# Semaphore waits tidied in the Q/K evacuation and in the output-finish step of a group-norm attention kernel

A Trainium2 kernel in raw Bass, reviewed for correctness before it was run.

## The reference

~~~python
import numpy as np
import jax
import jax.numpy as jnp
def _softmax(x, axis=-1):
    return jax.nn.softmax(x, axis=axis)
def _gelu(x):
    return jax.nn.gelu(x, approximate=True)
def _silu(x):
    return jax.nn.silu(x)
def _sigmoid(x):
    return jax.nn.sigmoid(x)
def _layernorm(x, axis=-1, eps=1e-5):
    m = jnp.mean(x, axis=axis, keepdims=True)
    v = jnp.var(x, axis=axis, keepdims=True)
    return (x - m) / jnp.sqrt(v + eps)
def _scatter_add(tgt, idx, src, axis=0):
    return tgt.at[idx].add(src)
def _segment_sum(src, seg, n):
    return jax.ops.segment_sum(src, seg, n)
kernel_name = 'mk_conv_seq_d1_conv_nchw512_372756'
def setup_inputs(seed: int = 0):
    np.random.seed(seed)
    _w = jnp.asarray
    def _rec_inputs():
        import jax
        import jax.numpy as jnp
        _gk = jax.random.key(seed)
        x = 7.22e-05 + 1 * jax.random.normal(jax.random.fold_in(_gk, 1), (16, 512, 32, 32), jnp.float32)
        return x
    x = _rec_inputs()
    def _L0_conv_setup():
        import jax, jax.numpy as jnp
        import numpy as np
        NUM_GROUPS = 32
        EPS = 1e-06
        NUM_HEADS = 8
        def group_norm32(x, gamma, beta):
            b, c, h, w = x.shape
            xf = x.astype(jnp.float32).reshape(b, NUM_GROUPS, -1)
            mean = xf.mean(axis=-1, keepdims=True)
            var = xf.var(axis=-1, keepdims=True)
            xn = ((xf - mean) * jax.lax.rsqrt(var + EPS)).reshape(b, c, h, w)
            xn = xn * gamma[None, :, None, None] + beta[None, :, None, None]
            return xn.astype(x.dtype)
        key = jax.random.key(seed)
        ks = jax.random.split(key, 4)
        b, c, h, w = (16, 512, 32, 32)
        x = jax.random.normal(ks[0], (b, c, h, w), dtype=jnp.float32)
        w_qkv = jax.random.normal(ks[1], (3 * c, c), dtype=jnp.float32) * (1.0 / np.sqrt(c))
        b_qkv = jnp.zeros((3 * c,), dtype=jnp.float32)
        w_proj = jax.random.normal(ks[2], (c, c), dtype=jnp.float32) * (1.0 / np.sqrt(c))
        b_proj = jnp.zeros((c,), dtype=jnp.float32)
        gamma = jnp.ones((c,), dtype=jnp.float32)
        beta = jnp.zeros((c,), dtype=jnp.float32)
        return {'x': x, 'w_qkv': w_qkv, 'b_qkv': b_qkv, 'w_proj': w_proj, 'b_proj': b_proj, 'gamma': gamma, 'beta': beta}
    _L0_conv_all = _L0_conv_setup()
    _L0_conv_in = {k: v for k, v in _L0_conv_all.items() if k in ('w_qkv', 'b_qkv', 'w_proj', 'b_proj', 'gamma', 'beta', )}
    del _L0_conv_all
    return {
        "x": x,
        "L0_conv_w_qkv": _L0_conv_in["w_qkv"],
        "L0_conv_b_qkv": _L0_conv_in["b_qkv"],
        "L0_conv_w_proj": _L0_conv_in["w_proj"],
        "L0_conv_b_proj": _L0_conv_in["b_proj"],
        "L0_conv_gamma": _L0_conv_in["gamma"],
        "L0_conv_beta": _L0_conv_in["beta"],
    }
def reference(x, L0_conv_w_qkv, L0_conv_b_qkv, L0_conv_w_proj, L0_conv_b_proj, L0_conv_gamma, L0_conv_beta):
    import jax
    import jax.numpy as jnp
    def _L0_conv_ref(x, w_qkv, b_qkv, w_proj, b_proj, gamma, beta):
        import jax, jax.numpy as jnp
        import numpy as np
        NUM_GROUPS = 32
        EPS = 1e-06
        NUM_HEADS = 8
        def group_norm32(x, gamma, beta):
            b, c, h, w = x.shape
            xf = x.astype(jnp.float32).reshape(b, NUM_GROUPS, -1)
            mean = xf.mean(axis=-1, keepdims=True)
            var = xf.var(axis=-1, keepdims=True)
            xn = ((xf - mean) * jax.lax.rsqrt(var + EPS)).reshape(b, c, h, w)
            xn = xn * gamma[None, :, None, None] + beta[None, :, None, None]
            return xn.astype(x.dtype)
        b, c, h, w = x.shape
        H = NUM_HEADS
        d = c // H
        n = h * w
        x_norm = group_norm32(x, gamma, beta)
        qkv = jnp.einsum('oc,bchw->bohw', w_qkv, x_norm) + b_qkv[None, :, None, None]
        q, k, v = jnp.split(qkv, 3, axis=1)
        q = q.reshape(b, H, d, n)
        k = k.reshape(b, H, d, n)
        v = v.reshape(b, H, d, n)
        scale = d ** (-0.5)
        attn = jnp.einsum('bhdn,bhdm->bhnm', q, k) * scale
        attn = jax.nn.softmax(attn, axis=-1)
        out = jnp.einsum('bhnm,bhdm->bhdn', attn, v).reshape(b, c, h, w)
        proj = jnp.einsum('oc,bchw->bohw', w_proj, out) + b_proj[None, :, None, None]
        return x + proj
    def _gn(v, G=32, eps=1e-5):
        B_, C_, H_, W_ = v.shape
        g = v.reshape(B_, G, C_ // G, H_, W_)
        m = jnp.mean(g, axis=(2, 3, 4), keepdims=True)
        s = jnp.var(g, axis=(2, 3, 4), keepdims=True)
        return ((g - m) / jnp.sqrt(s + eps)).reshape(v.shape)
    def _ln_c(v, eps=1e-6):
        m = jnp.mean(v, axis=1, keepdims=True)
        s = jnp.var(v, axis=1, keepdims=True)
        return (v - m) / jnp.sqrt(s + eps)
    def _ln_t(v, eps=1e-5):
        m = jnp.mean(v, axis=-1, keepdims=True)
        s = jnp.var(v, axis=-1, keepdims=True)
        return (v - m) / jnp.sqrt(s + eps)
    def _to_tokens(v):
        B_, C_, H_, W_ = v.shape
        return v.reshape(B_, C_, H_ * W_).transpose(0, 2, 1)
    def _from_tokens(t, like):
        B_, C_, H_, W_ = like.shape
        return t.transpose(0, 2, 1).reshape(B_, C_, H_, W_)
    x = _L0_conv_ref(x, L0_conv_w_qkv, L0_conv_b_qkv, L0_conv_w_proj, L0_conv_b_proj, L0_conv_gamma, L0_conv_beta)
    return x
_drawn_inputs = setup_inputs
def setup_inputs(seed=0):
    import zlib
    import numpy as np
    out = dict(_drawn_inputs(seed))
    spreads = {'L0_conv_b_qkv': (0.0, 0.1),
     'L0_conv_b_proj': (0.0, 0.1),
     'L0_conv_gamma': (1.0, 0.2),
     'L0_conv_beta': (0.0, 0.1)}
    factors = {}
    for name, (base, spread) in spreads.items():
        noise = np.random.default_rng([zlib.crc32(name.encode()), seed]).standard_normal(out[name].shape)
        drawn = base * np.exp(spread * noise) if base else spread * noise
        out[name] = jnp.asarray(drawn.astype(out[name].dtype))
    for name, factor in factors.items():
        out[name] = (out[name] * factor).astype(out[name].dtype)
    return out
~~~

## The kernel before

This version passed the check below.

Parts that the change does not touch are left out, as marked.

~~~python
import math
from contextlib import ExitStack
import concourse.bass as bass
from concourse import mybir
F32 = mybir.dt.float32
F32R = mybir.dt.float32r
F16 = mybir.dt.float16
BF16 = mybir.dt.bfloat16
ALU = mybir.AluOpType
ACT = mybir.ActivationFunctionType
AX = mybir.AxisListType
P = 128
BANK = 512
HEADS = 8
GROUPS = 32
EPS = 1e-6
W_UNIT = 256.0
X_UNIT = 32.0
V_UNIT = 1.0 / 256.0
P_UNIT = 16.0
def groupnorm_attention(
    nc: bass.Bass,
# ... lines 23 to 30 left out
):
    BATCH, C, HI, WI = x.shape
    N = HI * WI
    D = C // HEADS
    CT = C // P
    NT = N // P
    HALVES = N // BANK
    GSIZE = C // GROUPS
    PAIRS = HEADS // 2
    HSTEPS = HALVES * NT
    PSTEPS = 2 * HSTEPS
    STEPS = HEADS * HSTEPS
    WT = 4 * CT
# ... lines 44 to 48 left out
    with ExitStack() as ctx:
        def sb(name, shape, dt):
            return ctx.enter_context(nc.sbuf_tensor(name, shape, dt))
        def sem(name):
            return ctx.enter_context(nc.semaphore(name))
# ... lines 54 to 61 left out
        VW = 2 * D + 1
        vb = sb("vb", [P, 2, NT, 2, VW], F16)
        RING = 4
# ... lines 65 to 98 left out
        def bank(name):
            return ctx.enter_context(nc.psum_tensor(name, [P, BANK], F32))
        S = [bank("S0"), bank("S1")]
        M = [bank("M0"), bank("M1")]
        O = [bank("O0"), bank("O1")]
        G = [bank("G0"), bank("G1")]
# ... lines 105 to 118 left out
        xs_done, xhi_done, xh_ready = sem("xs_done"), sem("xhi_done"), sem("xh_ready")
        qk_mm, qk_evac, k_hi, qk_split, q_lo = (
            sem(n) for n in ("qk_mm", "qk_evac", "k_hi", "qk_split", "q_lo"))
        v_mm, v_hi, v_ready = sem("v_mm"), sem("v_hi"), sem("v_ready")
        max_mm, reduced, mx_neg, mx_hi, mx_cast, mx_tr, mx_ready = (
# ... lines 124 to 128 left out
        y_mm, y_evac = sem("y_mm"), sem("y_evac")
        y_stored = [sem("y_stored0"), sem("y_stored1")]
        TILE_ORDER = [*range(2 * CT, 3 * CT), *range(2 * CT), *range(3 * CT, 4 * CT)]
        def counts(eng, b):
# ... lines 133 to 144 left out
        QK_STEPS = 3
        OT_AT = 4 * QK_STEPS
        V_AT = OT_AT + HALVES
        Y_AT = V_AT + NT
        MX_TR_AT = NT + 1
        block = ctx.enter_context(nc.Block())
        @block.sync
        def _(sp):
# ... lines 153 to 158 left out
            def load_w(i):
                t = TILE_ORDER[i]
                if i >= 4:
                    sp.wait_ge(s_wg, 2 * (i - 4) + 2)
                src = wqkv_d[t] if t < 3 * CT else wproj_d[t - 3 * CT]
                sp.dma_start(w_nat[:, i % 4, :], src).then_inc(s_w[i % 4], 16)
            for i in range(4):
# ... lines 166 to 170 left out
            def store(at, last_b):
                for t in range(CT):
                    wait(sp, y_evac, at(2 * CT, -2 * CT + 2 * t + 2))
                    sp.dma_start(out_d[last_b, t], yb[:, t % 2, :]).then_inc(y_stored[t % 2], 16)
            def batch(b, first=False, last=False):
                at = counts(sp, b)
# ... lines 177 to 187 left out
            for i in range(2):
                sp.wait_ge(y_stored[i], 16 * BATCH * CT // 2)
        @block.tensor
        def _(pe):
# ... lines 192 to 225 left out
            def max_transpose(at, head):
                row = 0 if head % 2 else D
                wait(pe, mx_cast, at(HEADS, head + 1))
                dst = M[0][row:row + 2 * NT, 0:P // 2].bitcast(BF16)
# ... lines 230 to 271 left out
                mm.then_inc(y_mm, 1)
            pe.wait_ge(s_const, 1)
            for i in range(WT):
                if i == CT:
                    pe.wait_ge(s_diag, 1)
                    for j in range(2 * CT):
                        mm = nc.tensor.matmul(M[j // CT][:, (j % CT) * P:(j % CT + 1) * P], ones32[:, :],
                                              diag[:, j, :], start=True, stop=True)
                    mm.then_inc(s_rows, 1)
                pe.wait_ge(s_wlo, i + 1)
                if i >= 2:
                    pe.wait_ge(s_wtev_hi, i - 1)
                    pe.wait_ge(s_wtev_lo, i - 1)
                for dst, src in ((S[i % 2], phi), (G[i % 2], plo)):
                    for k in range(CT):
                        mm = nc.tensor.transpose(dst[:, 0:C // 2].bitcast(F16)[:, k * P:(k + 1) * P], src[:, i % RING, k * P:(k + 1) * P],
                                                 ident16[:, :])
                mm.then_inc(s_wtr, 1)
            at = counts(pe, 0)
            mean_matmul(at, 0)
            var_matmul(at, 0)
            pe.wait_ge(s_wtev_hi, WT)
            pe.wait_ge(s_wtev_lo, WT)
            pe.wait_ge(xh_ready, CT)
            for group in range(4):
                wait(pe, qk_evac, group - 1)
                project_qk(at, 0, group, 0, parts=1)
            for mt in range(NT):
                if mt % 4 == 0:
                    pe.wait_ge(qk_evac, 3 + mt // 4)
                project_v(at, 0, mt)
            pe.wait_ge(qk_split, 4)
            pe.wait_ge(q_lo, 2)
            pe.wait_ge(var_read, 1)
            for t in range(NT):
                max_tiles(at, 0, t)
            max_transpose(at, 0)
            scores(at, 0)
            scores(at, 1)
            def batch(b, first=False, last=False):
                at = counts(pe, b)
                for p in range(PAIRS):
                    has_next = not (last and p == PAIRS - 1)
                    has_prev = not (first and p == 0)
                    for t in range(PSTEPS):
                        s = PSTEPS * p + t
                        head, u = s // HSTEPS, s % HSTEPS
                        more = has_next or head < HEADS - 1
                        if s + 2 < STEPS or not last:
                            scores(at, s + 2)
                        if t == 0:
                            wait(pe, v_ready, at(2 * PAIRS, 2 * p + 2))
                        if u == 0 and more:
                            if (head + 1) % 2 == 0:
                                wait(pe, qk_split, at(4 * PAIRS, 4 * (p + 1) + 4))
                                wait(pe, q_lo, at(2 * PAIRS, 2 * (p + 1) + 2))
                            if p == 2 and t == HSTEPS and not last:
                                wait(pe, var_read, at(1, 2))
                        if u < NT and more:
                            max_tiles(at, head + 1, u)
                        if u == MX_TR_AT and more:
                            max_transpose(at, head + 1)
                        if t < OT_AT and has_next:
                            group, part = t // QK_STEPS, t % QK_STEPS
                            if part == 0:
                                if group >= 2:
                                    wait(pe, qk_evac, at(4 * PAIRS, 4 * (p + 1) + group - 1))
                                elif p == 1 and not first:
                                    wait(pe, y_evac, at(2 * CT, -1 + group))
                                else:
                                    wait(pe, v_ready, at(2 * PAIRS, 2 * p + group + 1))
                                if group == 0 and p == PAIRS - 1:
                                    wait(pe, xh_ready, at(CT, 2 * CT))
                            project_qk(at, p + 1, group, part)
                        if OT_AT <= t < V_AT and has_prev:
                            half = t - OT_AT
                            if has_next:
                                wait(pe, qk_evac, at(4 * PAIRS, 4 * (p + 1) + 3 + half))
                            else:
                                wait(pe, v_ready, at(2 * PAIRS, 2 * p + half + 1))
                            transpose_outputs(at, p - 1, half)
                        if V_AT <= t < Y_AT and has_next:
                            mt = t - V_AT
                            if mt % 4 == 0:
                                if has_prev:
                                    wait(pe, ot_ready, at(2 * PAIRS, 2 * (p - 1) + mt // 4 + 1))
                                else:
                                    wait(pe, qk_evac, at(4 * PAIRS, 4 * (p + 1) + 3 + mt // 4))
                            project_v(at, p + 1, mt)
                        if Y_AT <= t < Y_AT + 2 * CT and p == 0 and not first:
                            i = t - Y_AT
                            if i < 2:
                                wait(pe, v_ready, at(2 * PAIRS, 2 + i + 1))
                            else:
                                wait(pe, y_evac, at(2 * CT, -2 * CT + i - 1))
                            if i < 2:
                                wait(pe, ot_ready, at(2 * PAIRS, 0))
                            project_out(i)
                        if p == 2 and t == NT + 2 and not last:
                            wait(pe, reduced, at(STEPS, HSTEPS * (head + 1) + HSTEPS))
                            mean_matmul(at, 1)
                        if p == 2 and t == NT + 5 and not last:
                            var_matmul(at, 1)
                        values(at, s)
            batch(0, first=True)
            with pe.Fori(1, BATCH - 1) as b:
                batch(b)
            batch(BATCH - 1, last=True)
            at = counts(pe, BATCH)
            for half in range(HALVES):
                pe.wait_ge(ot_ready, 2 * PAIRS * BATCH - 4 + half + 1)
                transpose_outputs(at, -1, half)
            for i in range(2 * CT):
                if i < 2:
                    pe.wait_ge(ot_ready, 2 * PAIRS * BATCH)
                else:
                    pe.wait_ge(y_evac, 2 * CT * (BATCH - 1) + i - 1)
                project_out(i)
        @block.scalar
        def _(act):
            def evac_qk(at, pair, group):
                t = pair % PAIRS + PAIRS * (group // 2)
                n = 4 * pair + group
                wait(act, qk_mm, at(4 * PAIRS, n + 1))
                wait(act, qk_split, at(4 * PAIRS, n - 1))
                if group < 2:
                    wait(act, q_lo, at(2 * PAIRS, 2 * pair - (0 if group == 0 else 0)))
                else:
                    wait(act, q_lo, at(2 * PAIRS, 2 * pair + group - 1))
                nc.scalar.activation(qk32[:, group % 2, :], G[group % 2][:, :], ACT.Identity,
                                     bias=bias[:, t:t + 1], scale=osc[:, t:t + 1]).then_inc(qk_evac, 1)
            def evac_v(at, pair, i):
                wait(act, v_mm, at(2 * PAIRS, 2 * pair + i + 1))
                wait(act, pv_mm, at(STEPS, PSTEPS * (pair - 1)))
                dst = vb[:, pair % 2, 4 * i:4 * i + 4, :, 0:D]
                src = G[i][:, :].rearrange("p (m h d) -> p m h d", m=4, h=2)
                nc.scalar.mul(dst, src, V_UNIT).then_inc(v_hi, 1)
            def evac_ot(at, pair, half):
                wait(act, ot_mm, at(2 * PAIRS, 2 * pair + half + 1))
                if pair == 0:
                    wait(act, y_mm, at(2 * CT, 0))
                nc.scalar.copy(oT[:, 0, pair % PAIRS, half * BANK:(half + 1) * BANK], G[half][:, :]).then_inc(ot_hi, 1)
            for i in range(WT):
                t = TILE_ORDER[i]
                act.wait_ge(s_wg, 2 * i + 1)
                if i >= 1:
                    act.wait_ge(s_n2, i)
                nc.scalar.activation(scrap2, xs[:, i % 2, 0:C], ACT.Square, accum_out=n2[:, t:t + 1]).then_inc(s_n2, 1)
                act.wait_ge(s_f, i + 1)
                if i >= 2:
                    act.wait_ge(s_wlo, i - 1)
                nc.scalar.activation(w_scaled[:, i % 2, :], xs[:, i % 2, 0:C], ACT.Copy,
                                     scale=fsc[:, t:t + 1]).then_inc(s_wsc, 1)
                act.wait_ge(s_wsc, i + 1)
                if i >= RING:
                    act.wait_ge(s_wtr, i - RING + 1)
                nc.scalar.copy(phi[:, i % RING, :], w_scaled[:, i % 2, :]).then_inc(s_whi, 1)
                act.wait_ge(s_wtr, i + 1)
                src = S[i % 2][:, 0:C // 2].bitcast(F16).rearrange("p (k n) -> p k n", k=CT)
                nc.scalar.copy(wT[:, 0, :, t * P:(t + 1) * P], src).then_inc(s_wtev_hi, 1)
            at = counts(act, 0)
            for group in range(4):
                evac_qk(at, 0, group)
            evac_v(at, 0, 0)
            evac_v(at, 0, 1)
            def batch(b, first=False, last=False):
                at = counts(act, b)
                for p in range(PAIRS):
                    has_next = not (last and p == PAIRS - 1)
                    has_prev = not (first and p == 0)
                    for t in range(PSTEPS):
                        s = PSTEPS * p + t
                        wait(act, scores_mm, at(STEPS, s + 1))
                        wait(act, pv_mm, at(STEPS, s + 1 - RING))
                        for dst in (phi, p32):
                            e = nc.scalar.activation(dst[:, s % RING, :], S[s % 2][:, :], ACT.Exp,
                                                     bias=math.log(P_UNIT), scale=float(D) ** -0.5)
                        e.then_inc(exp_done, 1)
                        f = t - 2
                        if 0 <= f < OT_AT and f % QK_STEPS == QK_STEPS - 1 and has_next:
                            evac_qk(at, p + 1, f // QK_STEPS)
                        if OT_AT <= f < V_AT and has_prev:
                            evac_ot(at, p - 1, f - OT_AT)
                        if f in (V_AT + 3, V_AT + 7) and has_next:
                            evac_v(at, p + 1, (f - V_AT) // 4)
            batch(0, first=True)
            with act.Fori(1, BATCH - 1) as b:
                batch(b)
            batch(BATCH - 1, last=True)
            at = counts(act, BATCH)
            evac_ot(at, -1, 0)
            evac_ot(at, -1, 1)
        @block.vector
        def _(dve):
            fold = [0]
            def link(ins):
                fold[0] += 1
                ins.then_inc(s_fold, 1)
                dve.wait_ge(s_fold, fold[0])
            LINKS = 8
            def group_stats(at, n):
                for t in range(CT):
                    wait(dve, x_loaded[t], at(16, 16 * n + 16))
                    for half in range(2):
                        last = nc.vector.bn_stats(bnst[:, t, half, :], xin[:, t, half * BANK:(half + 1) * BANK])
                last.then_inc(bn_done, 1)
                wait(dve, bn_done, at(1, n + 1))
                nc.vector.memset(carrier[:, :], 0.0)
                for t in range(CT):
                    last = nc.vector.bn_aggr(mv[:, t, :], bnst[:, t, :, :].rearrange("p a b -> p (a b)"))
                last.then_inc(stats_done, 1)
            def gn_wait(at, n, i):
                wait(dve, gn_link, at(LINKS, LINKS * n + i))
            def group_deviation(at, n):
                wait(dve, mean_mm, at(1, n + 1))
                nc.vector.tensor_copy(gn[:, GMEAN, :], M[1][:, 0:CT]).then_inc(gn_link, 1)
                gn_wait(at, n, 1)
                nc.vector.tensor_tensor(gn[:, DEV, :], mv[:, :, 0], gn[:, GMEAN, :], ALU.subtract).then_inc(gn_link, 1)
                gn_wait(at, n, 2)
                nc.vector.tensor_tensor(gn[:, SQ, :], gn[:, DEV, :], gn[:, DEV, :], ALU.mult).then_inc(gn_link, 1)
                gn_wait(at, n, 3)
                nc.vector.tensor_tensor(gn[:, VARC, :], gn[:, SQ, :], mv[:, :, 1], ALU.add).then_inc(dev_done, 1)
            def group_rstd(at, n):
                wait(dve, var_mm, at(1, n + 1))
                nc.vector.tensor_scalar(gn[:, VAR, :], M[1][:, 0:CT], EPS, None, ALU.add).then_inc(var_read, 1)
                wait(dve, var_read, at(1, n + 1))
                wait(dve, powered, at(1, n + 1))
                nc.vector.tensor_tensor(gn[:, RS1, :], gn[:, RS0, :], gn[:, RS0, :], ALU.mult).then_inc(gn_link, 1)
                gn_wait(at, n, 4)
                nc.vector.tensor_tensor(gn[:, RS2, :], gn[:, RS1, :], gn[:, VAR, :], ALU.mult).then_inc(gn_link, 1)
                gn_wait(at, n, 5)
                nc.vector.tensor_scalar(gn[:, RS3, :], gn[:, RS2, :], -0.5 * X_UNIT, 1.5 * X_UNIT,
                                        ALU.mult, ALU.add).then_inc(gn_link, 1)
                gn_wait(at, n, 6)
                nc.vector.tensor_tensor(gn[:, RSTD, :], gn[:, RS0, :], gn[:, RS3, :], ALU.mult).then_inc(gn_link, 1)
                gn_wait(at, n, 7)
                nc.vector.tensor_copy(gn[:, SQ, :], gn[:, RSTD, :]).then_inc(gn_link, 1)
                gn_wait(at, n, 8)
            def normalise(at, n, t):
                if t < 2:
                    wait(dve, y_stored[t], at(32, 32 * (n - 1)))
                wait(dve, xh_ready, at(CT, CT * n + t - 1))
                nc.vector.tensor_scalar(xs[:, t % 2, :], xin[:, t, :], gn[:, GMEAN, t:t + 1], gn[:, RSTD, t:t + 1],
                                        ALU.subtract, ALU.mult).then_inc(xs_done, 1)
                wait(dve, xs_done, at(CT, CT * n + t + 1))
                nc.vector.tensor_copy(xh[:, 0, t, :], xs[:, t % 2, :]).then_inc(xhi_done, 1)
                wait(dve, xhi_done, at(CT, CT * n + t + 1))
                nc.vector.tensor_tensor(xh[:, 1, t, :], xs[:, t % 2, :], xh[:, 0, t, :], ALU.subtract).then_inc(xh_ready, 1)
            def split_qk(at, pair, group):
                par, half = pair % 2, group % 2
                cols = slice(half * BANK, (half + 1) * BANK)
                n = 4 * pair + group
                wait(dve, qk_evac, at(4 * PAIRS, n + 1))
                wait(dve, scores_mm, at(STEPS, PSTEPS * (pair - 1)))
                a, b = qk32[0:D, half, :], qk32[D:P, half, :]
                if group < 2:
                    nc.vector.tensor_copy(qk[0:D, par, 0, Q1, cols], a)
                    nc.vector.tensor_copy(qk[D:P, par, 0, Q1, cols], a)
                    nc.vector.tensor_copy(qk[0:D, par, 1, Q1, cols], b)
                    nc.vector.tensor_copy(qk[D:P, par, 1, Q1, cols], b).then_inc(qk_split, 1)
                else:
                    nc.vector.tensor_copy(qk[0:D, par, 0, K1, cols], a)
                    nc.vector.tensor_copy(qk[0:D, par, 0, K2, cols], a)
                    nc.vector.tensor_copy(qk[D:P, par, 1, K1, cols], b)
                    nc.vector.tensor_copy(qk[D:P, par, 1, K2, cols], b).then_inc(k_hi, 1)
                    wait(dve, k_hi, at(2 * PAIRS, 2 * pair + half + 1))
                    nc.vector.tensor_tensor(qk[D:P, par, 0, K1, cols], a, qk[0:D, par, 0, K1, cols].bitcast(F32),
                                            ALU.subtract)
                    nc.vector.tensor_tensor(qk[0:D, par, 1, K1, cols], b, qk[D:P, par, 1, K1, cols].bitcast(F32),
                                            ALU.subtract).then_inc(qk_split, 1)
            def split_v(at, pair, i):
                wait(dve, v_hi, at(2 * PAIRS, 2 * pair + i + 1))
                v = vb[:, pair % 2, 4 * i:4 * i + 4, :, :].rearrange("p m h c -> p (m h) c")
                src = G[i][:, :].rearrange("p (m d) -> p m d", d=D)
                nc.vector.scalar_tensor_tensor(out=v[:, :, D + 1:VW], in0=src, scalar=V_UNIT, in1=v[:, :, 0:D],
                                               op0=ALU.mult, op1=ALU.subtract).then_inc(v_ready, 1)
            def split_ot(at, pair, half):
                cols = slice(half * BANK, (half + 1) * BANK)
                wait(dve, ot_hi, at(2 * PAIRS, 2 * pair + half + 1))
                nc.vector.tensor_tensor(oT[:, 1, pair % PAIRS, cols], G[half][:, :], oT[:, 0, pair % PAIRS, cols],
                                        ALU.subtract).then_inc(ot_ready, 1)
            def reduce_tiles(at, head, t):
                if t == 0:
                    wait(dve, mx_neg, at(HEADS, head))
                for half in range(HALVES):
                    wait(dve, max_mm, at(STEPS, HSTEPS * head + 2 * t + half + 1))
                    nc.vector.reduce_max(mx2[:, t, half:half + 1], M[half][:, :], AX.X).then_inc(reduced, 1)
            def cast_maxima(at, head):
                wait(dve, reduced, at(STEPS, HSTEPS * head + HSTEPS))
                wait(dve, mx_tr, at(HEADS, head))
                nc.vector.tensor_reduce(nmx[:, :], mx2[:, :, :], AX.X, ALU.max, negate=True).then_inc(mx_neg, 1)
                wait(dve, mx_neg, at(HEADS, head + 1))
                nc.vector.tensor_copy(mxp[:, 0:NT], nmx[:, :]).then_inc(mx_hi, 1)
                wait(dve, mx_hi, at(HEADS, head + 1))
                nc.vector.tensor_tensor(mxp[:, NT:2 * NT], nmx[:, :], mxp[:, 0:NT], ALU.subtract).then_inc(mx_cast, 1)
            def place_maxima(at, head):
                par, hd = head // 2 % 2, head % 2
                row = 0 if hd else D
                wait(dve, mx_tr, at(HEADS, head + 1))
                src = M[0][row:row + 2 * NT, 0:P // 2].bitcast(BF16).unsqueeze(1).broadcast_to([2 * NT, NT, P])
                dst = qk[row:row + 2 * NT, par, hd, Q2, :].rearrange("p (t n) -> p t n", n=P)
                nc.vector.tensor_tensor(dst, src, mask[row:row + 2 * NT, :].unsqueeze(2).broadcast_to([2 * NT, NT, P]), ALU.mult).then_inc(mx_ready, 1)
            def outputs(at, head, half):
                par, hd = head // 2 % 2, head % 2
                n = 2 * head + half
                o = O[half][:, 0:4 * (D + 1)].rearrange("p (j c) -> p j c", c=D + 1)
                wait(dve, pv_mm, at(STEPS, NT * (n + 1)))
                wait(dve, o_evac, at(2 * HEADS, n))
                nc.vector.reciprocal(rec[:, :], o[:, :, D]).then_inc(o_rec, 1)
                wait(dve, o_rec, at(2 * HEADS, n + 1))
                wait(dve, ot_mm, at(2 * PAIRS, 2 * (head // 2 - 1)))
                nc.vector.tensor_tensor(on[:, par, 4 * half:4 * half + 4, hd * D:(hd + 1) * D], o[:, :, 0:D],
                                        rec[:, :].unsqueeze(2).broadcast_to([P, 4, D]), ALU.mult).then_inc(o_evac, 1)
            def finish(at, i):
                t, half = i // 2, i % 2
                cols = slice(half * BANK, (half + 1) * BANK)
                wait(dve, y_mm, at(2 * CT, -2 * CT + i + 1))
                if i == 0:
                    wait(dve, xh_ready, at(CT, 0))
                wait(dve, y_stored[t % 2], at(32, -32 + 16 * (t // 2)))
                nc.vector.scalar_tensor_tensor(out=yb[:, t % 2, cols], in0=G[half][:, :],
                                               scalar=osc[:, 3 * CT + t:3 * CT + t + 1], in1=xres[:, t, cols],
                                               op0=ALU.mult, op1=ALU.add).then_inc(y_evac, 1)
            def keep_residual(at, t):
                wait(dve, y_evac, at(2 * CT, 0))
                nc.vector.tensor_scalar(xres[:, t, :], xin[:, t, :], bias[:, 3 * CT + t:3 * CT + t + 1], None,
                                        ALU.add).then_inc(res_copied, 1)
            dve.wait_ge(s_row, 64)
            for i in range(WT):
                t = TILE_ORDER[i]
                row, brow = (gamma_r, beta_r) if t < 3 * CT else (vnorm_r, vbias_r)
                dve.wait_ge(s_w[i % 4], 16 * (i // 4 + 1))
                if i >= 2:
                    dve.wait_ge(s_wsc, i - 1)
                if i == 3 * CT:
                    dve.wait_ge(s_rowcp, 1)
                nc.vector.tensor_tensor(xs[:, i % 2, 0:C], w_nat[:, i % 4, :], row, ALU.mult).then_inc(s_wg, 1)
                dve.wait_ge(s_wg, 2 * i + 1)
                nc.vector.tensor_tensor_reduce(out=scrap, in0=w_nat[:, i % 4, :], in1=brow, scale=1.0, scalar=0.0,
                                               op0=ALU.mult, op1=ALU.add, accum_out=bsum[:, t:t + 1]).then_inc(s_wg, 1)
                dve.wait_ge(s_wg, 2 * i + 2)
                link(nc.vector.tensor_tensor(bias[:, t:t + 1], bsum[:, t:t + 1], bload[:, t:t + 1], ALU.add))
                dve.wait_ge(s_pow, i + 1)
                nc.vector.tensor_scalar(fsc[:, t:t + 1], rsc[:, t:t + 1], 1e15, W_UNIT, ALU.min, ALU.mult).then_inc(s_f, 1)
                dve.wait_ge(s_f, i + 1)
                link(nc.vector.reciprocal(rsc[:, t:t + 1], fsc[:, t:t + 1]))
                link(nc.vector.tensor_scalar(osc[:, t:t + 1], rsc[:, t:t + 1], 1.0 / X_UNIT, None, ALU.mult))
                if 2 * CT <= t < 3 * CT:
                    link(nc.vector.tensor_scalar(vsc[:, t - 2 * CT:t - 2 * CT + 1], rsc[:, t:t + 1],
                                                 W_UNIT, None, ALU.mult))
                if i == CT - 1:
                    dve.wait_ge(s_const, 1)
                    for j in range(2 * CT):
                        col = vsc[:, j:j + 1] if j < CT else bias[:, CT + j:CT + j + 1]
                        last = nc.vector.tensor_scalar(diag[:, j, :], ident32[:, :], col, None, ALU.mult)
                    last.then_inc(s_diag, 1)
                if i == CT:
                    dve.wait_ge(s_rows, 1)
                    nc.vector.tensor_copy(vnorm_r, M[0][:, :])
                    nc.vector.tensor_copy(vbias_r, M[1][:, :]).then_inc(s_rowcp, 1)
                dve.wait_ge(s_whi, i + 1)
                if i >= RING:
                    dve.wait_ge(s_wtr, i - RING + 1)
                nc.vector.tensor_tensor(plo[:, i % RING, :], w_scaled[:, i % 2, :], phi[:, i % RING, :],
                                        ALU.subtract).then_inc(s_wlo, 1)
                dve.wait_ge(s_wtr, i + 1)
                src = G[i % 2][:, 0:C // 2].bitcast(F16).rearrange("p (k n) -> p k n", k=CT)
                nc.vector.tensor_copy(wT[:, 1, :, t * P:(t + 1) * P], src).then_inc(s_wtev_lo, 1)
            at = counts(dve, 0)
            group_stats(at, 0)
            group_deviation(at, 0)
            group_rstd(at, 0)
            dve.wait_ge(s_wlo, WT)
            dve.wait_ge(s_wsc, WT)
            for t in range(CT):
                normalise(at, 0, t)
            for group in range(4):
                split_qk(at, 0, group)
            split_v(at, 0, 0)
            split_v(at, 0, 1)
            for t in range(NT):
                reduce_tiles(at, 0, t)
            cast_maxima(at, 0)
            place_maxima(at, 0)
            def batch(b, first=False, last=False):
                at = counts(dve, b)
                for p in range(PAIRS):
                    has_next = not (last and p == PAIRS - 1)
                    has_prev = not (first and p == 0)
                    for t in range(PSTEPS):
                        s = PSTEPS * p + t
                        head, u = s // HSTEPS, s % HSTEPS
                        more = has_next or head < HEADS - 1
                        if s % NT == 0 and (s > 0 or not first):
                            outputs(at, (s // NT - 1) // 2, (s // NT - 1) % 2)
                        if u < NT and more:
                            reduce_tiles(at, head + 1, u)
                        if u == NT and more:
                            cast_maxima(at, head + 1)
                        if u == NT + 1 and more:
                            place_maxima(at, head + 1)
                        f = t - 2
                        if 0 <= f < OT_AT and f % QK_STEPS == QK_STEPS - 1 and has_next:
                            split_qk(at, p + 1, f // QK_STEPS)
                        if OT_AT <= f < V_AT and has_prev:
                            split_ot(at, p - 1, f - OT_AT)
                        if f in (V_AT + 3, V_AT + 7) and has_next:
                            split_v(at, p + 1, (f - V_AT) // 4)
                        if Y_AT <= t - 1 < Y_AT + 2 * CT and p == 0 and not first:
                            finish(at, t - 1 - Y_AT)
                        if p == 1 and NT + 2 <= t < NT + 2 + CT:
                            keep_residual(at, t - NT - 2)
                        if not last:
                            if p == 1 and t == PSTEPS - NT:
                                group_stats(at, 1)
                            if p == 2 and t == NT + 3:
                                group_deviation(at, 1)
                            if p == 2 and t == NT + 6:
                                group_rstd(at, 1)
                            if p == 2 and t in (Y_AT + 1, Y_AT + 3, Y_AT + 5, Y_AT + 7):
                                if t == Y_AT + 1:
                                    wait(dve, v_mm, at(2 * PAIRS, 2 * PAIRS))
                                normalise(at, 1, (t - Y_AT - 1) // 2)
            batch(0, first=True)
            with dve.Fori(1, BATCH - 1) as b:
                batch(b)
            batch(BATCH - 1, last=True)
            at = counts(dve, BATCH)
            outputs(at, -1, 1)
            split_ot(at, -1, 0)
            split_ot(at, -1, 1)
            for i in range(2 * CT):
                finish(at, i)
        @block.gpsimd
        def _(pool):
            made = [0]
            def then(ins):
                made[0] += 1
                ins.then_inc(s_made, 1)
                pool.wait_ge(s_made, made[0])
            def constant(tile, value):
                then(nc.gpsimd.memset(tile, value))
            def select(tile, op, fill, base, pattern, mult):
                then(nc.gpsimd.affine_select(out=tile, in_=tile, compare_op=op, fill=fill, base=base,
                                             pattern=pattern, channel_multiplier=mult))
# ... lines 717 to 734 left out
            def split_q(at, pair, group):
# ... lines 736 to 739 left out
                nc.gpsimd.tensor_tensor(qk[D:P, par, 1, Q2, cols], qk32[D:P, group, :],
                                        qk[D:P, par, 1, Q1, cols].bitcast(F32), ALU.subtract).then_inc(q_lo, 1)
            for i in range(WT):
                t = TILE_ORDER[i]
# ... lines 744 to 751 left out
            split_q(at, 0, 1)
            pool.wait_ge(q_lo, 2)
            def batch(b, first=False, last=False):
                at = counts(pool, b)
                for p in range(PAIRS):
                    has_next = not (last and p == PAIRS - 1)
                    for t in range(PSTEPS):
# ... lines 759 to 765 left out
                        if has_next and f in (QK_STEPS - 1, 2 * QK_STEPS - 1):
                            wait(pool, plo_done, at(STEPS, s + 1))
                            split_q(at, p + 1, f // QK_STEPS)
                            wait(pool, q_lo, at(2 * PAIRS, 2 * (p + 1) + f // QK_STEPS + 1))
            batch(0, first=True)
            with pool.Fori(1, BATCH - 1) as b:
                batch(b)
            batch(BATCH - 1, last=True)
_INS = ["x", "L0_conv_w_qkv", "L0_conv_b_qkv", "L0_conv_w_proj", "L0_conv_b_proj", "L0_conv_gamma", "L0_conv_beta"]
def kernel(**inputs):
# ... lines 776 to 781 left out
    for name in _INS:
        a = _np.ascontiguousarray(inputs[name])
        arrays[f"in_{name}_dram"] = a
        args.append(nc.dram_tensor(f"in_{name}_dram", a.shape, _mybir.dt.from_np(a.dtype), kind="ExternalInput").ap())
    shape = _np.asarray(inputs["x"]).shape
    args.append(nc.dram_tensor("out_0_dram", shape, _mybir.dt.float32, kind="ExternalOutput").ap())
# ... lines 788 to 791 left out
~~~

## The change

The edit simplifies two sets of waits without changing the arithmetic. In `evac_qk` the branch on `group` becomes a single expression, `max(0, group - 1)`, for the `q_lo` target. In `finish`, only the second use of each `yb` slot within a batch waits on `y_stored`. The first two tiles rely on the `y_stored` wait that `normalise` already makes on the same engine, so the vector queue carries fewer waits.

~~~diff
--- before.py
+++ after.py
@@ -393,12 +393,9 @@
                 t = pair % PAIRS + PAIRS * (group // 2)
                 n = 4 * pair + group
                 wait(act, qk_mm, at(4 * PAIRS, n + 1))
                 wait(act, qk_split, at(4 * PAIRS, n - 1))
-                if group < 2:
-                    wait(act, q_lo, at(2 * PAIRS, 2 * pair - (0 if group == 0 else 0)))
-                else:
-                    wait(act, q_lo, at(2 * PAIRS, 2 * pair + group - 1))
+                wait(act, q_lo, at(2 * PAIRS, 2 * pair + max(0, group - 1)))
                 nc.scalar.activation(qk32[:, group % 2, :], G[group % 2][:, :], ACT.Identity,
                                      bias=bias[:, t:t + 1], scale=osc[:, t:t + 1]).then_inc(qk_evac, 1)
             def evac_v(at, pair, i):
                 wait(act, v_mm, at(2 * PAIRS, 2 * pair + i + 1))
@@ -587,9 +584,10 @@
                 cols = slice(half * BANK, (half + 1) * BANK)
                 wait(dve, y_mm, at(2 * CT, -2 * CT + i + 1))
                 if i == 0:
                     wait(dve, xh_ready, at(CT, 0))
-                wait(dve, y_stored[t % 2], at(32, -32 + 16 * (t // 2)))
+                if t >= 2:
+                    wait(dve, y_stored[t % 2], at(32, -16))
                 nc.vector.scalar_tensor_tensor(out=yb[:, t % 2, cols], in0=G[half][:, :],
                                                scalar=osc[:, 3 * CT + t:3 * CT + t + 1], in1=xres[:, t, cols],
                                                op0=ALU.mult, op1=ALU.add).then_inc(y_evac, 1)
             def keep_residual(at, t):
~~~

## The check

The check is the build for the chip, then a run in the instruction-level simulator with its race detector on. The run must end, and the outputs must be finite and agree with the reference within bounds. The ways it can end:

A. it passes
B. a data race: two accesses to the same memory (SBUF, PSUM or DRAM) that nothing orders, a PSUM bank conflict among them
C. a semaphore race: a wait that different increments can meet, or an increment or clear that is not ordered with a wait and can change what the wait sees
D. deadlock or hang: instructions wait on each other for ever, whether the build finds the cycle, the simulator stops, or the run times out
E. NaN or inf turns up in an output or on the way
F. wrong values: finite, but they differ from the reference by more than the check allows
G. a read of memory that was never written or still holds another tile's data, or an access out of bounds
H. the build refuses the kernel: no space, an operand or instruction that the hardware rules do not allow, or a check of the builder such as low-precision accumulation
I. the chip stops the program with an error

## The review, before the run

**Sizes.** BATCH = 16, C = 512, CT = 4, N = 1024, NT = 8, HSTEPS = 16, PSTEPS = 32. OT_AT = 12, V_AT = 14, Y_AT = 22.

**`q_lo` wait in `evac_qk`.** The old offsets from `2 * pair` were 0, 0, 1, 2 for groups 0 to 3. `max(0, group - 1)` gives 0, 0, 1, 2. The targets are the same on every trip, so `qk32` reuse against Pool's `split_q` is unchanged.

**`y_stored` wait in `finish`, t = 2 and 3.** The old target was `-32 + 16 * (t // 2)` = -16, and the new one is `at(32, -16)`. They are identical.

**`y_stored` wait in `finish`, t = 0 and 1.** The old target was `at(32, -32)`, and it is now gone. It protected `yb[:, t % 2, :]`. SP's `sp.dma_start(out_d[last_b, t], yb[:, t % 2, :])` reads that slot for tiles 2 and 3 of the preceding output, and DVE then overwrites it with tiles 0 and 1 of the next.

*Inside the batches.* `finish` in batch b needs `y_stored` >= 32b - 32. In batch b-1, `normalise(at, 1, t)` for t = 0, 1 ran `wait(dve, y_stored[t], at(32, 32 * (n - 1)))`. With n = 1 that is 32(b-1), the same number, on the same engine and earlier in program order. It runs in pair 2 at steps 23 and 25, after the `finish` calls of pair 0. For batches 1 to 15 the dropped wait is therefore redundant. In batch 1 the target was 0.

*After the last batch.* `normalise` sits under `if not last:`, so batch 15 never runs it. DVE's `y_stored` knowledge per semaphore is:
- Batch 14 `normalise` waits for 448.
- Batch 15 `finish`, t = 2 and 3, waits for 32·15 - 16 = 464.
- The epilogue `at = counts(dve, BATCH)` then `finish(at, 0)` formerly waited for 32·16 - 32 = 480. It now waits for nothing on this semaphore.

The increment from 464 to 480 is the completion of the tile 2 and tile 3 stores of output 14. Those stores read `yb[:, 0, :]` and `yb[:, 1, :]`. Epilogue `finish` with i = 0..3 writes the same bytes.

*Other paths that might order the pair.* The remaining waits there are `y_mm` and, for i = 0, `xh_ready`. The tail `project_out` waits on `ot_ready` and `y_evac`. `y_evac` shows that DVE wrote the tile, not that the DMA has read it. In the shown code SP waits on `y_stored` only after all stores. `store` itself waits only on `y_evac`. The omitted SP and Pool lines have no evident reason to wait on it. Nothing visible orders the read with the write.

In time the store was issued most of a batch earlier, so the bytes have almost surely left and the values should be right. A detector that follows ordering through semaphores would still report the pair.

**Semaphore counts.** Without the 480 wait, the epilogue's tile 0 store can be issued before output 14's tile 2 store is known complete, and both increment `y_stored[0]`. The later wait for 496 needs both full increments from 464, so it cannot be met early. The overwrite of `yb` also precedes that second store. SP's final total of 512 per semaphore is unchanged.

**Safe.** Only waits were removed or rewritten to equal values, so no new deadlock appears. Shapes, dtypes, PSUM banks and numerics are untouched. G-bank reuse still goes through `y_evac` and `y_mm`.

**Least trust.** The first two output tiles of the epilogue, where DVE writes `yb` with no wait on the previous batch's tile 2 and 3 stores.

A 0.11, B 0.81, C 0.04, D 0.01, E 0.005, F 0.015, G 0.005, H 0.005, I 0.00

Forecast: B

## The result

The version failed with a data race.

~~~text
RaceCondition: Single-core race (core 0)
WRITE(xs) without proper synchronization with prior op READ(xs) that updates y_stored0 to 480, but this WRITE only waited on y_stored0 >= 464. The prior op is SDMA packets on HWDGE queue of SP (qSPDynamicHW) engines 0,1,2,3,4,5,6,7,8,9,10,11,12,13,14,15 (#142 on engine 0).
Prior Instruction I-178 :  SP DMACopy wait:S[y_evac]>=118 out=[dt.float32@out_0_dram_set+7602176:[[1024, 128], [1, 1024]]] in=[dt.float32@xs_set:[[2048, 128], [1, 1024]]] queue=qSPDynamicHW mode=Copy oob_is_err=True cce_op=AluOpType.bypass single_packet=False ant_dge_precooked=True  update:S[y_stored0]+=16
Current Instruction I-15154 : DVE TensorScalarPtr wait:S[xh_ready]>=64 out=[dt.float32@xs_set:[[2048, 128], [1, 512]]] in=[dt.float32@G0_set:[[512, 128], [1, 512]], dt.float32@osc_set+12:[[16, 128], [1, 1]], dt.float32@xres_set:[[4096, 128], [1, 512]]] op0=AluOpType.mult reverse0=False op1=AluOpType.add reverse1=False apply_transpose=False is_tensor_scalar_addr=False is_scalar_tensor_tensor=True is_tensor_tensor_scan=False negate_second_output=False  update:S[y_evac]++1
~~~

## The repair

A later version passed the same check. Against the failing version:

~~~diff
--- before.py
+++ after.py
@@ -573,26 +573,26 @@
                 n = 2 * head + half
                 o = O[half][:, 0:4 * (D + 1)].rearrange("p (j c) -> p j c", c=D + 1)
                 wait(dve, pv_mm, at(STEPS, NT * (n + 1)))
                 wait(dve, o_evac, at(2 * HEADS, n))
                 nc.vector.reciprocal(rec[:, :], o[:, :, D]).then_inc(o_rec, 1)
                 wait(dve, o_rec, at(2 * HEADS, n + 1))
                 wait(dve, ot_mm, at(2 * PAIRS, 2 * (head // 2 - 1)))
                 nc.vector.tensor_tensor(on[:, par, 4 * half:4 * half + 4, hd * D:(hd + 1) * D], o[:, :, 0:D],
                                         rec[:, :].unsqueeze(2).broadcast_to([P, 4, D]), ALU.mult).then_inc(o_evac, 1)
-            def finish(at, i):
+            def finish(at, i, ends=False):
                 t, half = i // 2, i % 2
                 cols = slice(half * BANK, (half + 1) * BANK)
                 wait(dve, y_mm, at(2 * CT, -2 * CT + i + 1))
                 if i == 0:
                     wait(dve, xh_ready, at(CT, 0))
-                if t >= 2:
-                    wait(dve, y_stored[t % 2], at(32, -16))
+                if t >= 2 or ends:
+                    wait(dve, y_stored[t % 2], at(32, -16 if t >= 2 else -32))
                 nc.vector.scalar_tensor_tensor(out=yb[:, t % 2, cols], in0=G[half][:, :],
                                                scalar=osc[:, 3 * CT + t:3 * CT + t + 1], in1=xres[:, t, cols],
                                                op0=ALU.mult, op1=ALU.add).then_inc(y_evac, 1)
             def keep_residual(at, t):
                 wait(dve, y_evac, at(2 * CT, 0))
                 nc.vector.tensor_scalar(xres[:, t, :], xin[:, t, :], bias[:, 3 * CT + t:3 * CT + t + 1], None,
                                         ALU.add).then_inc(res_copied, 1)
             dve.wait_ge(s_row, 64)
             for i in range(WT):
@@ -693,19 +693,19 @@
             batch(0, first=True)
             with dve.Fori(1, BATCH - 1) as b:
                 batch(b)
             batch(BATCH - 1, last=True)
             at = counts(dve, BATCH)
             outputs(at, -1, 1)
             split_ot(at, -1, 0)
             split_ot(at, -1, 1)
             for i in range(2 * CT):
-                finish(at, i)
+                finish(at, i, ends=True)
         @block.gpsimd
         def _(pool):
             made = [0]
             def then(ins):
                 made[0] += 1
                 ins.then_inc(s_made, 1)
                 pool.wait_ge(s_made, made[0])
             def constant(tile, value):
                 then(nc.gpsimd.memset(tile, value))
~~~

## Which parts matter

Each of these was run through the same check:

- only the part of the repair at lines 582 to 582 (from `def finish(at, i):`) of the failing version: failed with a data race, as before
- the repair without its part at lines 588 to 589 (from `if t >= 2:`) of the failing version: failed with a data race, as before
- the repair without its part at lines 702 to 702 (from `finish(at, i)`) of the failing version: failed with a data race, as before

## Why

**The lines.** The fault is the dropped `y_stored` wait for tiles 0 and 1 in `finish`. Before the change every call ran `wait(dve, y_stored[t % 2], at(32, -32 + 16 * (t // 2)))`. After it, only the calls with `t >= 2` wait on `y_stored`.

**The two accesses, counted.** One output is 512 · 1024 = 524288 elements.
- The DMA writes `out_0_dram_set+7602176`. That is 14 · 524288 + 2 · 131072, so output 14, tile 2.
- Its `S[y_evac]>=118` agrees: 8 · 14 + 2 · 2 + 2 = 118.
- Each output adds two increments of 16 to `y_stored0`, so this store raises it to 14 · 32 + 32 = 480.
- The DVE write waits on `S[xh_ready]>=64`. In `finish`, only `i == 0` makes that wait, with target `at(CT, 0)`. With CT = 4, 64 means `counts(dve, BATCH)`, so this is the first call after the last batch: output 15, tile 0, half 0.
- Both use the first slot of `yb`, which the tool names `xs`. `normalise` writes the same tensor.

**Order of events.**
1. In batch 15, pair 0, `finish` evacuates output 14. Its tile 2 waits for 32 · 15 - 16 = 464, which, of output 14's two stores from that slot, covers only tile 0's. SP then stores tile 2 from that slot.
2. After tile 2, DVE works through the rest of batch 15 without another wait on `y_stored[0]`. The `normalise` calls that contain one stand under `if not last:`.
3. The epilogue's `finish(at, 0)` overwrites the slot. The old target was 512 - 32 = 480; now there is none, so the newest guarantee is 464. This matches "this WRITE only waited on y_stored0 >= 464".

In batches 1 to 15 the wait was redundant. The preceding batch's `normalise(at, 1, t)` waits for 32(b - 1) on the same engine, which equals the dropped 32b - 32.

**The repair.** The changed condition and target, `if t >= 2 or ends:` with `-16 if t >= 2 else -32`, together with `finish(at, i, ends=True)` in the epilogue, restore the wait for 480. The write now follows completion of the store that reads the slot. This is a cure, not a silenced check: until DVE passes 480, it cannot produce the tile whose store would next raise `y_stored0`, so only the right store can meet the wait.

The runs of parts agree. The signature `ends=False` alone changes nothing. Without the condition, the flag is ignored. Without the epilogue's argument, the flag is never true. All three fail as before.

**No part in it.** The `evac_qk` rewrite gives the same targets (0, 0, 1, 2 above `2 * pair`) and stays in the passing version. The `t >= 2` target, -16, is also unchanged.

**Not settled.** By the same count, epilogue tile 1 races with output 14's tile 3 store on `y_stored1`. The check stopped at the first report, so that is not run. No run shows whether any value would have come out wrong.

## On a chip

The hazard is real on a chip: if output 14's tile 2 store were still reading the slot, output 14 could receive values of output 15, tile 0. By the code's step counts, the second half of output 14's tile 2 is evacuated in pair 0 of batch 15, with 99 steps of the batch still to come, so harm is unlikely, but only timing prevents it. The Trainium skill, "DMA: Bandwidth & Descriptors", gives the full completion increment as the ordering that a kernel has; no chip run is shown.

## The review in hindsight

The review was right about the letter, the buffer, the trip and the numbers. The step that decided it was to ask where the replacement wait lives: "`normalise` sits under `if not last:`, so batch 15 never runs it." It then listed DVE's known values of 448 and 464 against the needed 480. The tool printed 464 and 480.

It also closed the tempting side route: `y_evac` shows that DVE wrote the tile, not that the DMA has read it. It set aside the `evac_qk` rewrite by computing all four targets, and the repaired version, which keeps that rewrite, passes.

It left 0.11 on a pass without giving a reason; the one open route it named was a wait in the omitted SP or Pool lines. The tool's report shows that no such order existed. No real flaw appears in the argument. Its remark that the values should still be right remains not run.

## What to carry to other kernels

When a wait is removed because another wait on the same engine already covers it, find every caller of the changed function and check that the covering wait runs before each one. First and last trips that are peeled from the loop deserve a separate count, because a guard such as `if not last:` can drop the covering wait there alone. Write down the semaphore value that the engine last waited for and the value that the buffer's last reader produces. If the first is smaller, that semaphore does not order the reuse, however long ago the reader was issued, and another order, such as a chain of waits or an explicit drain, has to be shown.
